# A change to a kernel

A Trainium2 kernel in Tile for eight cores. Each change is traced through the code before it is run; then its result is given, and at the end why.

## The inputs

From the reference program:

~~~python
kernel_name = 'mk_macaron_d1_jaxref_r8_e6e42c'
~~~

The reference program's inputs, by name, type and shape, before any split over the cores:

~~~text
L0_attn_x: bfloat16 [32, 256, 128]
L0_attn_norm_w: bfloat16 [128]
L0_attn_in_proj_w: bfloat16 [512, 128]
L0_attn_conv_w: bfloat16 [256, 1, 4]
L0_attn_conv_b: bfloat16 [256]
L0_attn_x_proj_w: bfloat16 [160, 256]
L0_attn_dt_proj_w: bfloat16 [256, 128]
L0_attn_dt_proj_b: bfloat16 [256]
L0_attn_A_log: bfloat16 [256, 16]
L0_attn_D_param: bfloat16 [256]
L0_attn_out_proj_w: bfloat16 [128, 256]
L0_ffn_Wg: bfloat16 [128, 8]
L0_ffn_bg: bfloat16 [8]
L0_ffn_W1: bfloat16 [8, 128, 128]
L0_ffn_b1: bfloat16 [8, 128]
L0_ffn_W2: bfloat16 [8, 128, 128]
L0_ffn_b2: bfloat16 [8, 128]
~~~

## The kernel

This version passes the check below.

~~~python
import heapq
from concourse import mybir
import concourse.bass as bass
from concourse.masks import make_identity
AF = mybir.ActivationFunctionType
OP = mybir.AluOpType
AX = mybir.AxisListType
BF = mybir.dt.bfloat16
F32 = mybir.dt.float32
ET = mybir.EngineType
H = 128
NS = 4
T = 256
E = 8
N = 16
BIG = 1.0e30
CORES = 8
DTT = BF
def input_shard_spec():
    return {"L0_attn_x": (("core_a", "core_b", "hbm"), None, None)}
def kernel(tc, ins, outs):
    with tc.sbuf_pool(name="const", bufs=1) as cp, tc.sbuf_pool(name="work", bufs=2) as wp, \
            tc.psum_pool(name="pmm", bufs=3) as pmm, tc.psum_pool(name="py", bufs=1) as py:
        with tc.manual_schedule(engines={ET.Activation, ET.PE, ET.DVE, ET.Pool}):
            Kern(tc, ins, outs, cp, wp, pmm, py).build()
class Kern:
    def __init__(self, tc, ins, outs, cp, wp, pmm, py):
        self.tc, self.nc, self.ins, self.out = tc, tc.nc, ins, outs[0]
        self.cp, self.wp, self.pmm, self.py = cp, wp, pmm, py
        self.last, self.keep = {}, []
    def c(self, shape, dt=BF, name="t"):
        return self.cp.tile(list(shape), dt, name=name)
    def w(self, shape, dt=BF, name="t", bufs=None):
        return self.wp.tile(list(shape), dt, name=name, tag=name, **({} if bufs is None else {"bufs": bufs}))
    def pm(self, shape, dt=F32, name="mm"):
        return self.pmm.tile(list(shape), dt, name=name, tag="mm")
    def after(self, ins, prev):
        if prev is not None:
            self.tc.add_manual_dep(ins.ins, prev.ins.name, mybir.DependencyInfo(
                mybir.DependencyClass.NoSync, mybir.DependencyReason.DATA), reason="order")
    def group(self, tile, mms, first=True, last=True):
        prev = self.last.get(id(tile))
        for i, (o, l, r) in enumerate(mms):
            ins = self.nc.tensor.matmul(o, l, r, start=(first and i == 0), stop=(last and i == len(mms) - 1))
            self.after(ins, prev)
            prev = ins
        self.last[id(tile)] = prev
        self.keep.append(tile)
        return prev
    def evac(self, eng, o, i):
        if eng == "act":
            return self.nc.scalar.copy(o, i)
        return self.nc.vector.tensor_copy(o, i)
    def load(self):
        nc, ins, c = self.nc, self.ins, self.c
        dma = nc.sync.dma_start
        self.x0 = c([128, 8, H], BF, "x0")
        xin = ins["L0_attn_x"].rearrange("s (p j) h -> p s (j h)", j=2)
        x0v = self.x0[:].rearrange("p (s j) h -> p s (j h)", s=NS)
        self.wg = c([128, E], BF, "wg")
        self.bg = c([128, E], BF, "bg")
        self.b2 = c([128, H], BF, "b2")
        b1 = c([E, H], BF, "b1")
        al = c([128, 2, N], BF, "al")
        self.w1 = c([128, E, H], BF, "w1")
        self.w2 = c([128, E, H], BF, "w2")
        cw, inw, nw = c([128, 2, 128, 4], BF, "cw"), c([128, 4, H], BF, "inw"), c([128, 1], BF, "nw")
        xpw, xpw2 = c([128, 2 * 128], BF, "xpw"), c([32, 2 * 128], BF, "xpw2")
        dtw, vec, ow = c([128, 2, 128], BF, "dtw"), c([128, 3, 2], BF, "vec"), c([128, 2 * 128], BF, "ow")
        nc.vector.memset(self.bg[:], 0.0)
        nc.vector.memset(self.b2[:], 0.0)
        dma(out=x0v[:, 0], in_=xin[:, 0])
        dma(out=x0v[:, 1], in_=xin[:, 1])
        dma(out=self.wg[:], in_=ins["L0_ffn_Wg"][:, :])
        dma(out=self.bg[0:1, :], in_=ins["L0_ffn_bg"][:][None, :])
        dma(out=x0v[:, 2:4], in_=xin[:, 2:4])
        dma(out=b1[:], in_=ins["L0_ffn_b1"][:, :])
        dma(out=al[:], in_=ins["L0_attn_A_log"].rearrange("(a p) n -> p a n", p=128))
        dma(out=self.w1[:], in_=ins["L0_ffn_W1"].rearrange("e h i -> h e i"))
        dma(out=cw[:].rearrange("p a d k -> p (a d k)"),
            in_=ins["L0_attn_conv_w"].rearrange("d o k -> (d o k)").partition_broadcast(128))
        dma(out=inw[:], in_=ins["L0_attn_in_proj_w"].rearrange("(a p) h -> p a h", p=128))
        dma(out=self.w2[:], in_=ins["L0_ffn_W2"].rearrange("e i h -> i e h"))
        dma(out=self.b2[0:E, :], in_=ins["L0_ffn_b2"][:, :])
        dma(out=nw[:], in_=ins["L0_attn_norm_w"][:][:, None])
        dma(out=xpw[:], in_=ins["L0_attn_x_proj_w"][0:128, :])
        dma(out=dtw[:], in_=ins["L0_attn_dt_proj_w"].rearrange("(a p) r -> p a r", p=128))
        dma(out=xpw2[:], in_=ins["L0_attn_x_proj_w"][128:160, :])
        for i, k in enumerate(["L0_attn_conv_b", "L0_attn_dt_proj_b", "L0_attn_D_param"]):
            dma(out=vec[:, i], in_=ins[k].rearrange("(a p) -> p a", p=128))
        dma(out=ow[:], in_=ins["L0_attn_out_proj_w"][:, :])
        self.raw = dict(b1=b1, inw=inw, cw=cw, nw=nw, vec=vec, xpw=xpw, xpw2=xpw2, dtw=dtw, al=al, ow=ow)
    def prep_ffn(self):
        nc, c, raw = self.nc, self.c, self.raw
        V = nc.vector
        self.idb = c([128, 128], BF, "idb")
        make_identity(nc, self.idb[:])
        self.warm = c([128, 128], BF, "warm")
        V.memset(self.warm[:].bitcast(F32), 0.0)
        self.mhalf = c([128, 16], F32, "mhalf")
        V.memset(self.mhalf[:], -0.5)
        self.ones = c([128, 128], BF, "ones")
        V.memset(self.ones[:].bitcast(F32), 0.0)
        V.memset(self.ones[0:1, :], 1.0)
        self.rev = c([128, E], F32, "rev")
        for e in range(E):
            V.memset(self.rev[:, e:e + 1], float(E - e))
        self.oh = [c([128, 4, 128], BF, "oh%d" % i) for i in range(2)]
        for o in self.oh:
            V.memset(o[:].rearrange("p g t -> p (g t)").bitcast(F32), 0.0)
        self.ohi = 0
        self.wbc = c([128, 2, 144], BF, "wbc")
        V.memset(self.wbc[:].rearrange("p a m -> p (a m)").bitcast(F32), 0.0)
        self.gb = c([128, E, H], BF, "gb")
        V.memset(self.gb[:].rearrange("p e h -> p (e h)").bitcast(F32), 0.0)
        self.idx = self.w([128, 128, N], BF, "cb", bufs=3)
        ea = c([128, 2, N], F32, "ea")
        self.A = c([128, 2, N], F32, "A")
        scr = c([128, 1], F32, "scr")
        nc.scalar.activation(scr[:], self.mhalf[:, 0:1], AF.Exp)
        nc.scalar.copy(self.idx[:], self.idb[:, :, None].to_broadcast([128, 128, N]))
        nc.scalar.activation(ea[:], raw["al"][:], AF.Exp)
        self.ea = ea
        nc.scalar.activation(scr[:], self.mhalf[:, 0:1], AF.Gelu)
    def prep_pool(self):
        nc, c, raw = self.nc, self.c, self.raw
        G = nc.gpsimd
        zero = self.w([128, 128, N], BF, "dg", bufs=4)
        G.memset(zero[:].rearrange("p t n -> p (t n)").bitcast(F32), 0.0)
        for g in (2, 3, 0, 1):
            nc.sync.dma_start(out=self.dgd[g], in_=zero[:])
        yield self.t(("G", 0.9))
        yield "r1"
        nc.gpsimd.affine_select(self.gb[0:E], raw["b1"][:, None, :].to_broadcast([E, E, H]), pattern=[[-1, E], [0, H]],
                                base=0, channel_multiplier=1, compare_op=OP.is_equal, fill=-BIG)
        self.set("gb")
        yield self.t(("G", 1.5))
        yield "xh4"
        self.nwf = c([128, 1], F32, "nwf")
        G.tensor_copy(self.nwf[:], raw["nw"][:])
        self.set("nw")
        G.tensor_scalar(self.A[:], self.ea[:], -1.0, 0.0, OP.mult, OP.add)
        self.set("A")
        vecf = c([128, 3, 2], F32, "vecf")
        G.tensor_copy(vecf[:], raw["vec"][:])
        self.convb, self.dtb, dpar = vecf[:, 0], vecf[:, 1], vecf[:, 2]
        self.set("vec")
        yield self.t(("G", 0.5))
        for s0 in (0, 2):
            G.memset(self.dA[s0][:].rearrange("p a s n t -> p (a s n) t")[:, :, 0:1], 0.0)
        yield self.t(("G", 0.56))
        self.dD = c([128, 2, 128], BF, "dD")
        for a in range(2):
            G.tensor_scalar(self.dD[:, a], self.idb[:], dpar[:, a:a + 1], 1.0, OP.mult, OP.mult)
        yield self.t(("G", 0.7))
        self.set("dD")
    def prep_mamba(self):
        nc, c, raw = self.nc, self.c, self.raw
        V = nc.vector
        yield "nw"
        yield "gelu0"
        inwT = c([128, 4, 128], BF, "inwT")
        self.wkT = c([128, 2, 4, 128], BF, "wkT")
        self.wzT = inwT[:, 2:4]
        p = self.pm([128, 4, 128], BF)
        for a in range(4):
            nc.tensor.transpose(p[:, a], raw["inw"][:, a], self.idb[:])
        yield self.t(("P", 0.3))
        V.tensor_scalar(inwT[:], p[:], self.nwf[:], None, OP.mult)
        yield self.t(("D", 0.4))
        for a in range(2):
            V.tensor_tensor(self.wkT[:, a], inwT[:, a, None, :].to_broadcast([128, 4, 128]),
                            raw["cw"][:, a].rearrange("p d k -> p k d"), OP.mult)
            yield self.t(("D", 0.6))
        self.set("wkT")
        p = self.pm([128, 2, 128], BF)
        for a in range(2):
            nc.tensor.transpose(p[:, a], raw["dtw"][:, a], self.idb[:])
        yield self.t(("P", 0.16))
        dtwT = c([128, 256], BF, "dtwT")
        yield "gelu1"
        nc.scalar.copy(dtwT[:], p[:].rearrange("p a b -> p (a b)"))
        yield self.t(("A", 0.3))
        self.wdt = c([128, 2, 256], BF, "wdt")
        p = self.pm([128, 2, 256], F32)
        for a in range(2):
            self.group(p, [(p[:, a], raw["xpw"][:, a * 128:(a + 1) * 128], dtwT[:])])
        yield self.t(("P", 0.27))
        V.tensor_copy(self.wdt[:], p[:])
        yield self.t(("D", 0.6))
        p = self.pm([128, 2, 32], BF)
        for a in range(2):
            nc.tensor.transpose(p[:, a], raw["xpw2"][:, a * 128:(a + 1) * 128], self.idb[0:32, 0:32])
        yield self.t(("P", 0.16))
        V.tensor_copy(self.wbc[:, :, 0:32], p[:])
        self.set("wx")
        yield "silu0"
        self.owT = c([128, 2, 128], BF, "owT")
        p = self.pm([128, 2, 128], BF)
        for a in range(2):
            nc.tensor.transpose(p[:, a], raw["ow"][:, a * 128:(a + 1) * 128], self.idb[:])
        yield self.t(("P", 0.16))
        V.tensor_copy(self.owT[:], p[:])
        self.set("owT")
    def stats(self, src, ng, two):
        nc = self.nc
        st = self.w([128, ng, 6], F32, "st")
        mv = self.w([128, ng, 2], F32, "mv", bufs=4)
        for g in range(ng):
            nc.vector.bn_stats(st[:, g], src[:, g])
        for g in range(ng):
            nc.vector.bn_aggr(mv[:, g], st[:, g])
        k = 2 if two else 1
        ve = self.w([128, k, ng], F32, "ve%d" % k)
        nc.vector.tensor_scalar(ve[:, 0], mv[:, :, 1], 1e-5, None, OP.add)
        if two:
            nc.vector.tensor_scalar(ve[:, 1], mv[:, :, 1], 1.0 + 1e-6, 1e-11, OP.mult, OP.add)
        yield self.t(("D", 0.31 * ng + (0.3 if two else 0.2)))
        r = self.w([128, k, ng], F32, "r%d" % k, bufs=4)
        nc.gpsimd.tensor_tensor(r[:].rearrange("p a b -> p (a b)"), ve[:].rearrange("p a b -> p (a b)"),
                                self.mhalf[:, 0:k * ng], OP.pow)
        end = self.t(("G", 0.35 + 0.165 * k * ng))
        if "scan" not in self.flags:
            yield end
        return mv, r
    def norm(self, src, mv, r, ng, eng):
        nc = self.nc
        xh = self.w([128, ng, H], BF, "xh")
        if eng == "dve":
            for g in range(ng):
                nc.vector.tensor_scalar(xh[:, g], src[:, g], mv[:, g, 0:1], r[:, g:g + 1], OP.subtract, OP.mult)
            yield self.t(("D", 0.22 * ng))
        else:
            nb = self.w([128, ng], F32, "nb")
            nc.gpsimd.tensor_tensor(nb[:], mv[:, :, 0], r, OP.mult)
            nc.gpsimd.tensor_scalar(nb[:], nb[:], -1.0, 0.0, OP.mult, OP.add)
            if eng == "act":
                yield self.t(("G", 0.4)) + self.margin()
                for g in range(ng):
                    nc.scalar.activation(xh[:, g], src[:, g], AF.Identity, bias=nb[:, g:g + 1], scale=r[:, g:g + 1])
                yield self.t(("A", 0.39 * ng))
            else:
                for g in range(ng):
                    nc.gpsimd.tensor_scalar(xh[:, g], src[:, g], r[:, g:g + 1], nb[:, g:g + 1], OP.mult, OP.add)
                yield self.t(("G", 0.42 * ng)) + self.margin()
        return xh
    def front(self, f, src, ng, eng, ev):
        nc, V = self.nc, self.nc.vector
        mv, r = yield from self.stats(src, ng, False)
        if "r" in f:
            self.set(f["r"])
        xh = yield from self.norm(src, mv, r[:, 0], ng, eng)
        if "xh" in f:
            self.set(f["xh"])
        if "tr" in f:
            yield f["tr"]
        p = self.pm([128, ng, 128], BF)
        for g in range(ng):
            nc.tensor.transpose(p[:, g], xh[:, g], self.idb[:])
        yield self.t(("P", 0.07 * ng))
        f["xhT"] = xhT = self.w([128, ng, 128], BF, "xhT", bufs=3)
        self.evac(ev, xhT[:], p[:])
        yield self.ev(ev, ng)
        lg = self.pm([128, ng, E])
        for g in range(ng):
            self.group(lg, [(lg[:, g], xhT[:, g], self.wg[:]), (lg[:, g], self.ones[:], self.bg[:])])
        yield self.t(("P", 0.1))
        if "early" in f:
            self.set("early")
            f["hps"] = hps = [self.pdb.tile([128, 4, T], F32, name="db") for _ in range(2)]
            for e in range(0, E, 2):
                self.group(hps[e // 4], [(hps[e // 4][:, (e + i) % 4], self.w1[:, e + i], xhT[:].rearrange("p g t -> p (g t)"))
                                         for i in range(2)], True, False)
            self.t(("P", 1.05))
        mx = self.w([128, ng], F32, "mx")
        key = self.w([128, ng, E], F32, "key")
        key2 = self.w([128, ng, E], F32, "key2")
        km = self.w([128, ng], F32, "km")
        oh = self.oh[self.ohi % 2]
        self.ohi += 1
        steps = [lambda: V.tensor_reduce(mx[:], lg[:], AX.X, OP.max),
                 lambda: V.tensor_tensor(key[:], lg[:], mx[:, :, None].to_broadcast([128, ng, E]), OP.is_ge),
                 lambda: V.tensor_tensor(key2[:], key[:], self.rev[:, None, :].to_broadcast([128, ng, E]), OP.mult),
                 lambda: V.tensor_reduce(km[:], key2[:], AX.X, OP.max),
                 lambda: V.tensor_tensor(oh[:, 0:ng, 0:E], key2[:], km[:, :, None].to_broadcast([128, ng, E]), OP.is_equal)]
        for n, st in enumerate(steps):
            st()
            if n == 4 or "scan" not in self.flags:
                yield self.t(("D", 0.09))
            else:
                self.t(("D", 0.22))
        p = self.pm([128, ng, 128], BF)
        for g in range(ng):
            nc.tensor.transpose(p[:, g], oh[:, g], self.idb[:])
        yield self.t(("P", 0.07 * ng))
        f["ohT"] = ohT = self.w([128, ng, 128], BF, "ohT", bufs=3)
        self.evac(ev, ohT[:], p[:])
        yield self.ev(ev, ng)
    def back(self, f, src, ng, dst, big=False, done=None, hold=None, split=False):
        nc = self.nc
        xhT, ohT = f["xhT"], f["ohT"]
        yield "gb"
        xf = xhT[:].rearrange("p g t -> p (g t)")
        of = ohT[:].rearrange("p g t -> p (g t)")
        per = 512 // (ng * 128)
        hts, ends = [], []
        if split:
            ypt = [self.py.tile([128, T], F32, name="yp") if g else self.pm([128, T]) for g in range(ng)]
            yps = [t[:, 0:H] for t in ypt]
        elif not hold:
            yp = self.pm([128, ng, H])
        ymm = lambda g, e: (yp[:, g], hts[e // per][:, e % per, g * 128:(g + 1) * 128], self.w2[:, e])
        fed = 0
        for e0 in range(0, E, per):
            if "hps" in f:
                hp2 = f["hps"][e0 // 4]
                hp = hp2[:, e0 % 4:e0 % 4 + 2]
                for e in (e0, e0 + 2) if e0 % 4 == 0 else ():
                    self.group(hp2, [(hp2[:, (e + i) % 4], self.gb[:, e + i], of) for i in range(2)], False, True)
            elif big:
                hp2 = self.phead.tile([128, per, ng * 128], F32, name="hp")
                hp = hp2[:]
            else:
                hp2 = self.pm([128, per, ng * 128])
                hp = hp2[:]
            for i in range(per if "hps" not in f else 0):
                self.group(hp2, [(hp[:, i], self.w1[:, e0 + i], xf), (hp[:, i], self.gb[:, e0 + i], of)])
            hT = self.w([128, per, ng * 128], BF, "hT", bufs=8)
            hts.append(hT)
            nc.scalar.activation(hT[:], hp, AF.Gelu)
            ends.append(self.t(("P", 0.26 if "hps" in f else 0.52), ("A", 0.48)) + self.now)
            if "hps" in f:
                continue
            yield max(0.3, self.free["P"] - self.now, ends[-2] + 0.2 - self.now if len(ends) > 1 and not big else 0.0)
            if e0 >= 2 * per and not hold:
                mm = [ymm(0, e) for e in range(fed, fed + per)]
                if fed == 0:
                    mm = [(yp[:, 0], ohT[:, 0], self.b2[:])] + mm
                self.group(yp, mm, fed == 0, False)
                self.t(("P", 0.07 * len(mm)))
                fed += per
        if done:
            self.set(done)
        if not split:
            yield max(0.0, ends[-1] - self.now)
        if split:
            for e0 in range(fed, E, per):
                for g in range(ng):
                    self.group(ypt[g], ([(yps[g], ohT[:, g], self.b2[:])] if e0 == 0 else []) +
                               [(yps[g], hts[e // per][:, e % per, g * 128:(g + 1) * 128], self.w2[:, e])
                                for e in range(e0, e0 + per)], e0 == 0, e0 + per == E)
            yield self.t(("P", 0.3))
        if hold:
            yield hold
            yp = self.pm([128, ng, H])
        if not split:
            if hold:
                for g in range(ng):
                    mm = [(yp[:, g], ohT[:, g], self.b2[:])] + [ymm(g, e) for e in range(E)]
                    for i in (0, 5):
                        self.group(yp, mm[i:i + 5], i == 0, i == 5)
                        self.t(("P", 0.32))
                        yield 0.6
            else:
              self.group(yp, ([] if fed else [(yp[:, 0], ohT[:, 0], self.b2[:])]) + [ymm(0, e) for e in range(fed, E)],
                       fed == 0, True)
            for g in range(1, 1 if hold else ng):
                if big:
                    self.t(("P", 0.3 if g == 1 else 0.6))
                else:
                    yield self.t(("P", 0.3 if g == 1 else 0.6))
                self.group(yp, [(yp[:, g], ohT[:, g], self.b2[:])] + [ymm(g, e) for e in range(E)])
            yield self.t(("P", 0.6))
        if done:
            self.set("y" + done[-1])
        dst = dst if isinstance(dst, list) else [(0, ng, dst)]
        for g0, n, d in dst:
            eng = nc.vector
            if split:
                for g in range(g0, g0 + n):
                    eng.scalar_tensor_tensor(d[:, g - g0], yps[g], 0.5, src[:, g], OP.mult, OP.add)
            else:
                eng.scalar_tensor_tensor(d, yp[:, g0:g0 + n], 0.5, src[:, g0:g0 + n], OP.mult, OP.add)
        end = self.t(("D", 0.1 + 0.13 * ng))
        if not hold:
            yield end
    def pre(self, ch, s0, q, ns, eng, ev, dgdma, gates, big=False):
        nc, V = self.nc, self.nc.vector
        ng = ns * 2
        w = ns * 0.12
        src = self.x1[:, (s0 + q) * 2:(s0 + q) * 2 + ng]
        mv, r = yield from self.stats(src, ng, True)
        xnT = self.w([128, ns, T + 3], BF, "xnT")
        nc.gpsimd.memset(xnT[:, :, 0:3], 0.0)
        xh = yield from self.norm(src, mv, r[:, 1], ng, eng)
        p = self.pm([128, ng, 128], BF)
        for g in range(ng):
            nc.tensor.transpose(p[:, g], xh[:, g], self.idb[:])
        yield self.t(("P", 0.07 * ng))
        self.evac(ev, xnT[:, :, 3:].rearrange("p s (t j) -> p s j t", j=2), p[:].rearrange("p (s j) t -> p s j t", j=2))
        yield self.ev(ev, ng)
        yield gates[0]
        yield "wkT"
        yield "vec"
        xp, sz, dt = ch["xp"], ch["sz"], ch["dt"]
        tile = (lambda: self.phead.tile([128, ns, T], F32, name="hp")) if big else (lambda: self.pm([128, ns, T]))
        sl = slice(q, q + ns)
        for a in range(2):
            p = tile()
            self.group(p, [(p[:], self.wkT[:, a, k], xnT[:, :, k:k + T]) for k in range(4)])
            nc.scalar.activation(xp[:, a, sl], p[:], AF.Silu, bias=self.convb[:, a:a + 1])
            self.t(("P", 4 * w), ("A", 0.15 + 2 * w))
            yield self.free["P"] - self.now
        for a in range(2):
            p = tile()
            self.group(p, [(p[:], self.wzT[:, a], xnT[:, :, 3:3 + T])])
            nc.scalar.activation(sz[:, a, sl], p[:], AF.Silu)
            self.t(("P", w), ("A", 0.05 + 2 * w))
            yield self.free["P"] - self.now
        self.set(gates[1])
        yield max(0.0, self.free["A"] - self.now)
        yield "wx"
        yield gates[2]
        for a in range(2):
            p = tile()
            self.group(p, [(p[:], self.wdt[:, k, a * 128:(a + 1) * 128], xp[:, k, sl]) for k in range(2)])
            nc.scalar.activation(dt[:, a, sl], p[:], AF.Softplus, bias=self.dtb[:, a:a + 1])
            end0 = self.now + self.t(("P", 2 * w), ("A", 0.15 + 2 * w))
            yield self.free["P"] - self.now
        self.set(gates[3])
        pb = self.pm([128, ng, N])
        xpv = xp[:].rearrange("p a s (t j) -> p a s j t", j=2)
        for g in range(ng):
            self.group(pb, [(pb[:, g], xpv[:, a, q + g // 2, g % 2], self.wbc[:, a, 0:N]) for a in range(2)])
        if s0 + q == 1:
            pc = self.pm([128, ns, T])
            self.group(pc, [(pc[:], self.wbc[:, a, N:N + 128], xp[:, a, sl]) for a in range(2)])
            self.t(("P", 2 * w))
            yield "pre0"
        else:
            yield self.t(("P", 0.1))
        bt = self.w([128, ng, N], BF, "bt")
        self.evac(ev, bt[:], pb[:])
        dgs = [self.w([128, 128, N], BF, "dg", bufs=4) for g in range(ng)]
        ch["dg"][q * 2:q * 2 + ng] = dgs
        if dgdma:
            dgd = self.dgd[:].rearrange("g a b n -> (g a b n)")
            diag = bass.AP(dgd.tensor, dgd.offset + (q * 2) * 128 * 2048, [[2048 + N, 128], [128 * 2048, ng], [1, N]])
            with nc.allow_non_contiguous_dma(reason="diagonal of B"):
                nc.sync.dma_start(out=diag, in_=bt[:])
            for g in range(ng):
                nc.sync.dma_start(out=dgs[g][:], in_=self.dgd[q * 2 + g])
        self.ev(ev, 1)
        if s0 + q != 1:
            pc = self.pm([128, ns, T])
            self.group(pc, [(pc[:], self.wbc[:, a, N:N + 128], xp[:, a, sl]) for a in range(2)])
            yield self.t(("P", 2 * w))
        ct = self.w([N, ns, T], BF, "ct")
        self.evac(ev, ct[:], pc[0:N])
        for s in range(ns):
            sg = s0 + q + s
            nc.sync.dma_start(out=self.cdram[sg], in_=ct[:, s])
            src_c = self.cdram[sg].rearrange("n t -> (n t)").partition_broadcast(128)
            cb = self.w([128, N, T], BF, "cb", bufs=3)
            ch["cb"][q + s] = cb
            nc.sync.dma_start(out=cb[:].rearrange("p n t -> p (n t)"), in_=src_c)
        self.ev(ev, ng)
        if not dgdma:
            V.tensor_tensor(dgs[0][:], self.idx[:], bt[:, 0, None, :].to_broadcast([128, 128, N]), OP.mult)
            self.t(("D", 1.15))
        yield max(0.0, end0 - self.now)
        u = self.w([128, 2, ns, T], BF, "u", bufs=1)
        V.tensor_tensor(u[:], dt[:, :, sl], xp[:, :, sl], OP.mult)
        self.t(("D", 0.33 * ns))
        self.set("u%d" % (s0 + q))
        if not dgdma:
            V.tensor_tensor(dgs[1][:], self.idx[:], bt[:, 1, None, :].to_broadcast([128, 128, N]), OP.mult)
            self.t(("D", 1.15))
        yield 0.15 + 0.33 * ns
        uT = ch["uT"]
        uv = u[:].rearrange("p a s (t j) -> p a s j t", j=2)
        for s in range(ns):
            p = self.pm([128, 2, 2, 128], BF)
            for j in range(2):
                for a in range(2):
                    nc.tensor.transpose(p[:, j, a], uv[:, a, s, j], self.idb[:])
            yield self.t(("P", 0.28))
            self.evac(ev, uT[:, (q + s) * 2:(q + s) * 2 + 2], p[:])
            yield self.ev(ev, 2)
            self.set("pre%d" % (s0 + q + s))
        r1p = self.w([128, ng], F32, "r1p")
        V.tensor_scalar(r1p[:], r[:, 0], 1.0, None, OP.add)
        mr = self.w([128, ng], F32, "mr")
        V.scalar_tensor_tensor(mr[:], mv[:, :, 0], -1.0, r[:, 0], OP.mult, OP.mult)
        self.t(("D", 0.14), ("A" if eng == "act" else "G", 0.42 * ng))
        for g in range(ng):
            if eng == "act":
                nc.scalar.activation(src[:, g], src[:, g], AF.Identity, bias=mr[:, g:g + 1], scale=r1p[:, g:g + 1])
            else:
                nc.gpsimd.tensor_scalar(src[:, g], src[:, g], r1p[:, g:g + 1], mr[:, g:g + 1], OP.mult, OP.add)
        self.set("res%d" % (s0 + q))
    def exps(self, ch, s0, gate):
        for a in range(2):
            yield gate[a]
            yield "A"
            self.t(("A", 1.28))
            sep = s0 == 0 and a == 0
            steps = [(0, 1, 0, 8), (0, 2, 8, N), (1, 2, 0, 8)] if sep else [(0, 2, 0, N)]
            for q0, q1, n0, n1 in steps:
                for n in range(n0, n1):
                    self.nc.scalar.activation(ch["dA"][:, a, q0:q1, n, 1:T], ch["dt"][:, a, q0:q1, 1:T], AF.Exp,
                                              scale=self.A[:, a, n:n + 1])
                    end = self.t(("A", 0.61 if q1 - q0 == 2 else 0.36))
                    if n % 4 == 3:
                        for q in range(q0, q1):
                            self.set("e%d_%d_%d" % (s0 + q, a, n - 3))
                    yield end - 0.3
            self.set("exps%d_%d" % (s0, a))
        self.set("exps%d" % s0)
    def scan(self, chs, on_dve):
        nc, V = self.nc, self.nc.vector
        units = [(s, a, n0) for s, a in ((0, 0), (1, 0), (0, 1), (1, 1), (2, 0), (2, 1), (3, 0), (3, 1))
                 for n0 in range(0, N, 4)]
        dbs, red, post, yps, ygs = {}, [], [], {}, {}
        def dbx(k):
            s, a, n0 = units[k]
            ch, q = chs[s // 2], s % 2
            dbs[k] = db = self.pdb.tile([128, 4, T], F32, name="db")
            idle = max(0.0, self.now - self.lastdb - 2.2)
            self.lastdb = self.now
            for _ in range(2 + min(2, int(idle / 0.35)) if k else 0):
                nc.tensor.matmul(db[:, 0], self.warm[:], self.warm[:, None, :].to_broadcast([128, 2, 128]), start=True, stop=True)
            dbv = db[:].rearrange("p n (t j) -> p n j t", j=2)
            for i in range(2):
                for j in range(2):
                    nc.tensor.matmul(dbv[:, 2 * i:2 * i + 2, j], ch["uT"][:, q * 2 + j, a],
                                     ch["dg"][q * 2 + j][:, :, n0 + 2 * i:n0 + 2 * i + 2].rearrange("p t n -> p n t"),
                                     start=True, stop=True)
        def reduce(k, hc):
            s, a, n0 = units[k]
            ch, q = chs[s // 2], s % 2
            if n0 == 0:
                yps[s, a] = self.py.tile([128, T], F32, name="yp")
            yp = yps[s, a]
            mms = [(yp[:], self.idb[:], hc[:, i]) for i in range(4)]
            if n0 == 0:
                mms = [(yp[:], self.dD[:, a], ch["xp"][:, a, q])] + mms
            self.group(yp, mms, n0 == 0, n0 == N - 4)
            if n0 == N - 4:
                post.append([tail(s, a), 0])
        def tail(s, a):
            ch, q = chs[s // 2], s % 2
            if a == 0:
                ygs[s] = self.w([128, 2, T], BF, "yg", bufs=3)
            yg = ygs[s]
            V.tensor_tensor(yg[:, a], yps[s, a][:], ch["sz"][:, a, q], OP.mult)
            self.t(("D", 0.33))
            if a == 0:
                return
            yield
            po = self.pm([128, 2, H])
            ygv = yg[:].rearrange("p a (t j) -> p a j t", j=2)
            for j in range(2):
                self.group(po, [(po[:, j], ygv[:, a, j], self.owT[:, a]) for a in range(2)])
            yield
            x1 = self.x1[:, s * 2:s * 2 + 2]
            V.tensor_tensor(x1, po[:], x1, OP.add)
            self.t(("D", 0.35))
            self.set("x%d" % s)
        def step_post(stages=(0, 1, 2)):
            for it in list(post):
                if it[1] in stages:
                    it[1] += 1
                    try:
                        next(it[0])
                    except StopIteration:
                        post.remove(it)
        yield "dD"
        yield "owT"
        gend = {}
        self.lastdb = self.now
        yield "sp1"
        yield "pre0"
        self.phead_cm.__exit__(None, None, None)
        self.pdb_cm = self.tc.psum_pool(name="pdb", bufs=2)
        self.pdb = self.pdb_cm.__enter__()
        dbx(0)
        self.t(("P", 0.6))
        yield "u1"
        for k, (s, a, n0) in enumerate(units):
            yield "pre%d" % s
            yield "e%d_%d_%d" % (s, a, n0)
            if k == 0:
                self.lastdb = self.now
                self.set("scan")
            if k + 1 < len(units) and "pre%d" % units[k + 1][0] in self.flags:
                dbx(k + 1)
            if k not in dbs:
                dbx(k)
            if post:
                step_post((0, 2))
                yield 0.0
            h = self.w([128, 4, T], BF, "h", bufs=3)
            hc = self.w([128, 4, T], BF, "hc", bufs=5)
            dA, cb = chs[s // 2]["dA"][:, a, s % 2, n0:n0 + 4], chs[s // 2]["cb"][s % 2][:, n0:n0 + 4]
            for half in ((slice(0, 2), slice(2, 4)) if k in on_dve else (slice(0, 4),)):
                V.tensor_tensor_scan(h[:, half].rearrange("p n t -> p (n t)"), dA[:, half].rearrange("p n t -> p (n t)"),
                                     dbs[k][:, half].rearrange("p n t -> p (n t)"), 0.0, OP.mult, OP.add)
                if k in on_dve:
                    V.tensor_tensor(hc[:, half], h[:, half], cb[:, half], OP.mult)
            self.t(("P", 0.75))
            end = self.t(("D", 2.18)) - 0.15 + self.now
            yield 0.8
            step_post((1,))
            yield 0.4
            while len(red) > 1:
                i = red[0][0]
                reduce(*red.pop(0))
                self.free["P"] = max(self.free["P"], gend[i]) + 0.6
            yield max(0.0, end - self.now)
            if k in on_dve:
                gend[k] = self.now + self.t(("D", 0.65))
            else:
                nc.gpsimd.tensor_tensor(hc[:], h[:], cb, OP.mult)
                gend[k] = self.now + self.t(("G", 2.08))
            red.append((k, hc))
        self.set("scanned")
        while red:
            reduce(*red.pop(0))
            yield 0.3
            step_post()
        while post:
            yield 0.5
            step_post()
        self.set("tail")
    def heat(self):
        while "u0" not in self.flags:
            if self.free["P"] < self.now + 0.1:
                self.dummies(1)
                self.t(("P", 0.18 if self.now < 8.5 else 0.12))
            yield 0.22 if self.now < 8.5 else 0.7 if self.now < 24.0 else 0.35
    def tailheat(self):
        yield "scanned"
        self.wtile = self.pdb.tile([128, 256], F32, name="db")
        heating = True
        while "m3" not in self.flags:
            if heating and "early" in self.flags:
                heating = False
                self.wtile = self.pm([128, T])
            if self.free["P"] < self.now + 0.1:
                self.dummies(1)
                self.t(("P", 0.12))
            yield 0.2
    def dummies(self, n):
        for _ in range(n):
            self.nc.tensor.matmul(self.wtile[:, 0:256], self.warm[:], self.warm[:, None, :].to_broadcast([128, 2, 128]), start=True, stop=True)
    def gather(self, s):
        tc, nc = self.tc, self.nc
        every = self.every[s]
        with tc.collective(replica_groups=[list(range(CORES))], shared_outs=[every[:]], sems=1) as cc:
            (recv,) = cc.sems
            inc = cc.remote_dma_broadcast_einops(every[:], self.mine[s][:], remote_sem=recv, repeat="R p f -> S p R f")
            cc.wait_inc(recv, inc, acquire=[every[:]])
        ov = self.out[:, :, :].rearrange("(r s) (p j) h -> s p r (j h)", s=NS, j=2)
        nc.sync.dma_start(out=ov[s], in_=every[:])
    def t(self, *ops):
        tm = self.now
        for e, d in ops:
            self.free[e] = tm = max(tm, self.free[e]) + d
            tm += 0.15
        return tm - self.now
    def margin(self):
        return 1.5 if "scan" in self.flags else 0.0
    def ev(self, eng, ng):
        return self.t(("A", 0.12 * ng + 0.05) if eng == "act" else ("D", 0.07 * ng + 0.08))
    def set(self, flag):
        self.flags.add(flag)
        for g in self.waiting.pop(flag, []):
            self.push(self.now, g)
    def push(self, t, g):
        self.seq += 1
        heapq.heappush(self.queue, (t, self.seq, g))
    def drive(self, *procs):
        self.flags, self.waiting, self.queue, self.seq, self.now = set(), {}, [], 0, 0.0
        self.free = dict(D=0.0, A=5.5, P=0.0, G=0.0)
        for t, g in procs:
            self.push(t, g)
        while self.queue:
            t, _, g = heapq.heappop(self.queue)
            self.now = max(t, self.now)
            while True:
                try:
                    r = next(g)
                except StopIteration:
                    break
                if isinstance(r, str):
                    if r in self.flags:
                        continue
                    self.waiting.setdefault(r, []).append(g)
                else:
                    self.push(self.now + max(r, 0.0), g)
                break
        assert not self.waiting, list(self.waiting)
    def chunk(self, s0):
        c = self.c
        return dict(xp=c([128, 2, 2, T], BF, "xp%d" % s0), sz=c([128, 2, 2, T], BF, "sz%d" % s0),
                    dt=c([128, 2, 2, T], DTT, "dt%d" % s0), cb=[None] * 2, dg=[None] * 4,
                    uT=c([128, 4, 2, 128], BF, "uT%d" % s0), dA=self.dA[s0])
    def build(self):
        nc, c = self.nc, self.c
        self.phead_cm = self.tc.psum_pool(name="phead", bufs=4)
        self.phead = self.phead_cm.__enter__()
        self.load()
        self.prep_ffn()
        self.x1 = c([128, 8, H], F32, "x1")
        self.cdram = nc.dram_tensor("cdram", [NS, N, T], BF)
        self.dgd = nc.dram_tensor("dgd", [4, 128, 128, N], BF)
        self.dA = {}
        for s0 in (0, 2):
            self.dA[s0] = c([128, 2, 2, N, T], BF, "dA%d" % s0)
        self.mine = [c([128, 2 * H], BF, "mine%d" % s) for s in range(NS)]
        self.every = [c([128, CORES, 2 * H], BF, "every%d" % s) for s in range(NS)]
        self.wtile = self.py.tile([128, 256], F32, name="yp")
        self.dummies(12)
        x0, x1 = self.x0, self.x1
        cA, cB = self.chunk(0), self.chunk(2)
        mv = lambda s: self.mine[s][:].rearrange("p (j h) -> p j h", j=2)
        def first(s, g0, g1, dgdma, gates):
            f = {"r": "r1"} if s == 1 else {}
            g = slice(2 * s, 2 * s + 2)
            yield from self.front(f, x0[:, g], 2, "dve", "dve")
            yield g0
            yield from self.back(f, x0[:, g], 2, x1[:, g], big=True, done=g1)
            yield from self.pre(cA, 0, s, 1, "dve", "dve", dgdma, gates, big=True)
        def second():
            f = {"xh": "xh4"}
            yield from self.front(f, x0[:, 4:8], 4, "act", "dve")
            yield "gelu1"
            yield from self.back(f, x0[:, 4:8], 4, x1[:, 4:8], big=True, done="geluB", hold="pre1")
            yield "pre1"
            yield from self.pre(cB, 2, 0, 2, "pool", "act", True, ("exps0_1", "siluB", "exps0_1", "spB"))
        def last(s, ns, eng, ev):
            f = {"early": True} if s == 3 else {}
            ng = 2 * ns
            for i in range(ns):
                yield "x%d" % (s + i)
            src = x1[:, 2 * s:2 * s + ng]
            yield from self.front(f, src, ng, eng, ev)
            yield "exps2"
            yield from self.back(f, src, ng, [(2 * i, 2, mv(s + i)) for i in range(ns)], split=s == 3)
            for i in range(ns):
                self.set("m%d" % (s + i))
        def out():
            yield "scanned"
            for s in range(NS):
                yield "m%d" % s
                self.gather(s)
        self.drive((2.1, first(0, "go", "gelu0", False, ("geluB", "silu0", "silu1", "sp0"))),
                   (2.6, first(1, "gelu0", "gelu1", True, ("geluB", "silu1", "silu1", "sp1"))),
                   (0.0, self.starter()), (1.0, self.prep_pool()), (1.0, self.prep_mamba()),
                   (4.2, second()), (2.6, self.heat()),
                   (0.0, self.exps(cA, 0, ("sp1", "sp1"))), (0.0, self.exps(cB, 2, ("pre3", "pre3"))),
                   (0.0, self.scan((cA, cB), (31,))),
                   (0.0, last(0, 2, "act", "act")), (0.0, last(2, 1, "act", "act")), (0.0, last(3, 1, "dve", "dve")),
                   (0.0, out()), (0.0, self.tailheat()))
        self.pdb_cm.__exit__(None, None, None)
    def starter(self):
        yield 0.1
        self.set("go")
~~~

## The check

Each version is built for the chip and then run in the instruction-level simulator with its race detector on. The run must end, and the outputs must be finite and agree with the reference within bounds. A version can fail by a data race, a semaphore race, a deadlock, NaN or inf, wrong values, a read of memory that it has not written, or a refusal by the build. The simulator fills memory that was never written with NaN and refuses most reads of bytes that still belong to an earlier tile. Tile gives a tile its slot at its first write; tiles of one tag take their slots in the order in which the code first writes them, while other ready work may be reordered; a deadlock over slots is found when the kernel is built.

## Change 1, to the kernel above

~~~diff
--- before.py
+++ after.py
@@ -223,6 +223,21 @@
         if "scan" not in self.flags:
             yield end
         return mv, r
+    def stats_act(self, src, ng, scr):
+        nc = self.nc
+        nm = self.w([128, ng], F32, "km")
+        ss = self.w([128, ng], F32, "mx")
+        for g in range(ng):
+            nc.scalar.activation(scr, src[:, g], AF.Identity, scale=-1.0 / H, accum_out=nm[:, g:g + 1])
+        for g in range(ng):
+            nc.scalar.activation(scr, src[:, g], AF.Square, bias=nm[:, g:g + 1], accum_out=ss[:, g:g + 1])
+        yield self.t(("A", 0.75 * ng))
+        ve = self.w([128, 1, ng], F32, "ve1")
+        nc.gpsimd.tensor_scalar(ve[:, 0], ss[:], 1.0 / H, 1e-5, OP.mult, OP.add)
+        r = self.w([128, 1, ng], F32, "r1", bufs=4)
+        nc.gpsimd.tensor_tensor(r[:, 0], ve[:, 0], self.mhalf[:, 0:ng], OP.pow)
+        self.t(("G", 0.5 + 0.165 * ng))
+        return nm, r
     def norm(self, src, mv, r, ng, eng):
         nc = self.nc
         xh = self.w([128, ng, H], BF, "xh")
@@ -232,8 +247,11 @@
             yield self.t(("D", 0.22 * ng))
         else:
             nb = self.w([128, ng], F32, "nb")
-            nc.gpsimd.tensor_tensor(nb[:], mv[:, :, 0], r, OP.mult)
-            nc.gpsimd.tensor_scalar(nb[:], nb[:], -1.0, 0.0, OP.mult, OP.add)
+            if len(mv.shape) == 2:
+                nc.gpsimd.tensor_tensor(nb[:], mv[:], r, OP.mult)
+            else:
+                nc.gpsimd.tensor_tensor(nb[:], mv[:, :, 0], r, OP.mult)
+                nc.gpsimd.tensor_scalar(nb[:], nb[:], -1.0, 0.0, OP.mult, OP.add)
             if eng == "act":
                 yield self.t(("G", 0.4)) + self.margin()
                 for g in range(ng):
@@ -246,7 +264,7 @@
         return xh
     def front(self, f, src, ng, eng, ev):
         nc, V = self.nc, self.nc.vector
-        mv, r = yield from self.stats(src, ng, False)
+        mv, r = yield from (self.stats_act(src, ng, f["act"]) if "act" in f else self.stats(src, ng, False))
         if "r" in f:
             self.set(f["r"])
         xh = yield from self.norm(src, mv, r[:, 0], ng, eng)
@@ -267,10 +285,13 @@
         yield self.t(("P", 0.1))
         if "early" in f:
             self.set("early")
-            f["hps"] = hps = [self.pdb.tile([128, 4, T], F32, name="db") for _ in range(2)]
+            ta, tb = self.pdb.tile([128, 4, T], F32, name="db"), self.pdb.tile([128, 4, T], F32, name="db")
+            t0 = self.pm([128, 2, T])
+            f["hps"] = hps = [(t0, t0[:]), (ta, ta[:, 0:2]), (ta, ta[:, 2:4]), (tb, tb[:, 0:2])]
             for e in range(0, E, 2):
-                self.group(hps[e // 4], [(hps[e // 4][:, (e + i) % 4], self.w1[:, e + i], xhT[:].rearrange("p g t -> p (g t)"))
-                                         for i in range(2)], True, False)
+                t, hp = hps[e // 2]
+                self.group(t, [(hp[:, i], self.w1[:, e + i], xhT[:].rearrange("p g t -> p (g t)")) for i in range(2)], True, False)
+            self.wtile = tb[:, 2]
             self.t(("P", 1.05))
         mx = self.w([128, ng], F32, "mx")
         key = self.w([128, ng, E], F32, "key")
@@ -296,7 +317,7 @@
         f["ohT"] = ohT = self.w([128, ng, 128], BF, "ohT", bufs=3)
         self.evac(ev, ohT[:], p[:])
         yield self.ev(ev, ng)
-    def back(self, f, src, ng, dst, big=False, done=None, hold=None, split=False):
+    def back(self, f, src, ng, dst, big=False, done=None, hold=None, split=False, late=None):
         nc = self.nc
         xhT, ohT = f["xhT"], f["ohT"]
         yield "gb"
@@ -313,10 +334,11 @@
         fed = 0
         for e0 in range(0, E, per):
             if "hps" in f:
-                hp2 = f["hps"][e0 // 4]
-                hp = hp2[:, e0 % 4:e0 % 4 + 2]
-                for e in (e0, e0 + 2) if e0 % 4 == 0 else ():
-                    self.group(hp2, [(hp2[:, (e + i) % 4], self.gb[:, e + i], of) for i in range(2)], False, True)
+                self.set("m3")
+                hp2, hp = f["hps"][e0 // 2]
+                for e in {0: (0,), 2: (2, 4), 4: (), 6: (6,)}[e0]:
+                    t, h = f["hps"][e // 2]
+                    self.group(t, [(h[:, i], self.gb[:, e + i], of) for i in range(2)], False, True)
             elif big:
                 hp2 = self.phead.tile([128, per, ng * 128], F32, name="hp")
                 hp = hp2[:]
@@ -350,6 +372,8 @@
                                [(yps[g], hts[e // per][:, e % per, g * 128:(g + 1) * 128], self.w2[:, e])
                                 for e in range(e0, e0 + per)], e0 == 0, e0 + per == E)
             yield self.t(("P", 0.3))
+        if late:
+            yield late
         if hold:
             yield hold
             yp = self.pm([128, ng, H])
@@ -642,11 +666,7 @@
     def tailheat(self):
         yield "scanned"
         self.wtile = self.pdb.tile([128, 256], F32, name="db")
-        heating = True
         while "m3" not in self.flags:
-            if heating and "early" in self.flags:
-                heating = False
-                self.wtile = self.pm([128, T])
             if self.free["P"] < self.now + 0.1:
                 self.dummies(1)
                 self.t(("P", 0.12))
@@ -740,14 +760,14 @@
             yield "pre1"
             yield from self.pre(cB, 2, 0, 2, "pool", "act", True, ("exps0_1", "siluB", "exps0_1", "spB"))
         def last(s, ns, eng, ev):
-            f = {"early": True} if s == 3 else {}
+            f = {"early": True} if s == 3 else {"act": self.mine[s][:, 0:H]}
             ng = 2 * ns
             for i in range(ns):
                 yield "x%d" % (s + i)
             src = x1[:, 2 * s:2 * s + ng]
             yield from self.front(f, src, ng, eng, ev)
             yield "exps2"
-            yield from self.back(f, src, ng, [(2 * i, 2, mv(s + i)) for i in range(ns)], split=s == 3)
+            yield from self.back(f, src, ng, [(2 * i, 2, mv(s + i)) for i in range(ns)], split=s == 3, late="x3" if s == 2 else None)
             for i in range(ns):
                 self.set("m%d" % (s + i))
         def out():
~~~

### Trace

1. Hunks in diff order.
 - `stats_act`: new. ACT writes `scr`, `nm` (tag "km") and `ss` (tag "mx"); Pool writes "ve1" and "r1".
 - `norm`: branch on `len(mv.shape) == 2`, which skips the negation.
 - `front`: selects `stats_act` on `f["act"]`.
 - `front`, early part: `t0` (tag "mm", one bank) and `ta`, `tb` (tag "db", two banks each). `hps` becomes four (tile, view) pairs, and `self.wtile = tb[:, 2]`.
 - `back`: new argument `late`; in the hps branch `self.set("m3")` and a reordered list of gb groups; later `if late: yield late`.
 - `tailheat`: the switch of `wtile` to a "mm" tile is removed.
 - `last`: f gets "act" with `self.mine[s][:, 0:H]` for s = 0 and 2; `late="x3"` for s == 2.

2. `stats_act` arithmetic. `Identity` with `scale=-1.0 / H` and `accum_out=nm[:, g:g + 1]` leaves minus the mean. `Square` with `bias=nm` sums (x - mean)^2, and Pool forms ss/H + 1e-5 and raises it to the power -0.5. The Trainium skill's ScalarE page says that the accumulator output adds results along the free dimension and that bias may be a per-partition pointer. The operands are SBUF and `src` is x1 in SBUF, so Pool touches no PSUM. In `norm`, nb = nm * r = -mean * r, as needed by `bias=nb`. The variable and sign agree with the old path.

3. Does the scratch in `mine` spoil data? For s = 0 the view is mine[0] columns 0..127, for s = 2 mine[2]. Both are rewritten over all 256 columns by the final `scalar_tensor_tensor` through `mv(s + i)` before m0 or m2 is set. mine[1] and mine[3] receive no scratch write. Closed for 0 and 2; for mine[3] this means that its only writer is the end of `back` in `last(3)`.

4. Tags "km" and "mx" with two slots: `front` later makes its own `mx` and `km` of the same shape. nm is last read by Pool in `norm`, ss by the first Pool instruction. Each old tile is finished without needing the new one, so no cycle.

5. PSUM sizes. "mm" has 3 one-bank slots, py one bank, "db" two slots of [128, 4, 256] F32 = 4096 bytes = two banks: 3 + 1 + 4 = 8. `t0` is 2 * 256 * 4 = 2048 bytes, one bank. ta[:, 0:2], ta[:, 2:4] and tb[:, 0:2] are each one bank, and tb[:, 2] starts at byte 2048 of tb, its second bank.
 The dummies with `start=True` clear only that bank's bits, as the Trainium skill's PSUM page describes for the zero region. They do not disturb the w1 sums in tb's first bank, and Gelu reads that first bank.

6. Groups: for each pair the first w1 matmul has start, the second finds clear bits and overwrites. The gb matmuls run with first=False and accumulate. The trips are e0 = 0: (0,); e0 = 2: (2, 4); e0 = 4: (); e0 = 6: (6,), so each of 0, 2, 4, 6 gets its bias group once, and before its Gelu. Closed.

7. Slots around `late`. `last(2)` has ng = 2, per = 2; yp is first written at e0 = 4 and stays live until x3. That leaves two "mm" slots for `po` of sample 3, which DVE reads and frees. After x3, `last(3)` needs p, lg, `t0` and the oh transpose; lg is freed by the first two DVE steps. `last(2)` resumes at the same model time and ends its yp in under about two microseconds, near when `last(3)` emits its first transpose. No live set is stuck at more than three.
 For "db", the tailheat tile is one, ta another, tb follows the old heat tile, which no code writes after `self.wtile = tb[:, 2]`. No cycle is seen.

8. The flag `m3`. Who waits on it? `tailheat` with `while "m3" not in self.flags`, and also `out`: `yield "m%d" % s` followed by `self.gather(s)`. Formerly m3 was set only at the end of `last(3)`, after `back` had emitted the write of mine[3]. Now `self.set("m3")` runs in the hps branch at e0 = 0. Does something still hold the gather back?

9. Run `drive` by hand. `out` passes "scanned", m0 and m1 after `last(0)`, then m2. `last(2)` resumes from `late` when x3 is set, emits its last groups with waits of about 0.3 and 0.6 plus small gaps, then its DVE step, and sets m2 about two model microseconds after x3. `last(3)` starts at x3 as well, and first spends about 0.8 on stats, 0.44 or more on norm, then the transpose, evacuation, logits, five routing steps, another transpose and evacuation. So `out` is most likely already in `waiting["m3"]` when `back` of `last(3)` begins.
 `set` then calls `self.push(self.now, g)`. The e0 loop does not yield because `if "hps" in f: continue`. After it the split matmuls are emitted and `yield self.t(("P", 0.3))` pushes `last(3)` to a later time. The heap pops `out` first, so `gather(3)` is traced.

10. What does `gather(3)` read? `cc.remote_dma_broadcast_einops(every[:], self.mine[s][:], ...)` reads mine[3]. At that moment the code has not issued `eng.scalar_tensor_tensor(d[:, g - g0], yps[g], 0.5, src[:, g], ...)`, which follows the yield in step 9. Tile follows the order in which instructions are traced, so the later write is at most a write after this read; it cannot become the producer. By step 3 nothing else writes mine[3], and the cp tile is not recycled.
 Could `last(2)` finish after `last(3)` and save it? Only if m2 came after the DVE write; step 9 gives several microseconds the other way.

11. Rest: `late` is unused for the other callers. The dummies stop at m3, a single time. The removed `self.pm([128, T])` heat tile has no other reader.

12. Weighing. The arithmetic, banks and slots close. The early `m3` releases the last gather ahead of the only write of mine[3], by the fixed trace order, so it occurs on every schedule. The bytes read are never written, so the forecast is a read of unwritten memory; NaN reaching the output is the next most likely way for the same fault to be reported.

Verdict before the run: it reads memory that it has not written, or goes out of bounds (chance of passing: 4 in 100).

### Result

The version read memory that it had not written, or went out of bounds.

~~~text
concourse.bass_interp.WorkerFailure: Worker process crashed during simulation: 1 (exit code 1), 2 (exit code 1), 3 (exit code 1), 4 (exit code 1), 5 (exit code 1), 7 (exit code 1), 8 (exit code 1)
Worker 1 raised RuntimeError: Attempt to read data for sbuf tensor mine3_192 (id: 41) accessed memory that's uninitialized
(The other workers' errors are in this exception's `raised`, and on stderr.)
~~~

## Trying a fix

Steps 8 to 10 found it. Worker 1's uninitialized read of sbuf tensor mine3_192 (id: 41) is gather(3) reading mine[3], released by the early `self.set("m3")` before its only write. A repair needs a separate flag to stop `tailheat`, leaving m3 to `last(3)`.

~~~diff
--- before.py
+++ after.py
@@ -335,5 +335,5 @@
         for e0 in range(0, E, per):
             if "hps" in f:
-                self.set("m3")
+                self.set("cool")
                 hp2, hp = f["hps"][e0 // 2]
                 for e in {0: (0,), 2: (2, 4), 4: (), 6: (6,)}[e0]:
@@ -667,5 +667,5 @@
         yield "scanned"
         self.wtile = self.pdb.tile([128, 256], F32, name="db")
-        while "m3" not in self.flags:
+        while "cool" not in self.flags:
             if self.free["P"] < self.now + 0.1:
                 self.dummies(1)
~~~

Only `tailheat` reads "cool", so the dummies still stop at e0 = 0, while `out` waits for the m3 that `last(3)` sets after the DVE writes of mine[3]. No tile is added and the order of the matmuls stays; the eight PSUM banks already built. What remains open is a fault the early crash hid, such as wrong values from `stats_act` or its accumulator output, which the trace's arithmetic makes unlikely. Chance of passing: 91 in 100.

The patched version passed the check.

The pass confirms that the early m3 was the fault: `gather(3)` now follows the writes of mine[3], and the outputs agree with the reference, `stats_act` included. The patch cures the fault without adding order beyond what that gather needs, and gives up no part of the change, since the dummies still stop at e0 = 0. No other place shows the slip; the patched version was not run on a chip.

## Why change 1 failed

The deciding rule comes from the kernel's code: a flag releases every generator that waits on it, and Tile takes dependencies from the order in which instructions are traced, so a write traced after the send cannot be its producer. Before the change, m3 was set only at the end of `last`, after `back` had traced the write.

A chip would be harmed too: the program sends mine[3] before its result is computed, so the receivers get stale bytes in the output for sample 3 (not run).

The trace in hindsight. Steps 8 to 10 decided it: the second meaning of m3, the wakeup of `out`, and the sole writer of mine[3]. The result settles the doubt whether m2 could come late enough to save the order: it does not.

Step 4 holds: `nm` and `ss` have the shape of the `km` and `mx` whose tags they share, [128, ng] F32. Steps 5 and 6 hold when recounted: eight PSUM banks, `t0` 2048 bytes, and the pair groups 0, 2, 4, 6 once each. Step 7 leaves one "mm" tile of `last(3)` out of its list: the first of `ypt`, which `back` takes with `self.pm([128, T])` when `split` is set. The omission does not touch the verdict. Step 12 says that the bytes read are never written; they are written later, by the DVE instructions that step 10 names, and are only unwritten at the time of the send.

The timing in step 9 was an estimate from the model's costs, and the absence of slot cycles in step 7 was argued rather than fully traced; the pass of the patched version supports the latter.

To carry over. When a change sets an existing scheduling flag earlier to stop one generator, list every generator that waits on that flag, and check that the data it announces has already been written in trace order.
